# A change to a kernel

A Trainium2 kernel in raw Bass. Each change is traced through the code before it is run; then its result is given, and at the end why.

## The inputs

From the reference program:

~~~python
kernel_name = 'mk_audio_tower_d1_tok_audfeat512_r4_2a58a2'
~~~

The reference program's inputs, by name, type and shape:

~~~text
x: float32 [128, 750, 32]
L0_tok_W: float32 [512, 128]
L0_tok_b: float32 [128]
L0_attn_Wq: float32 [8, 128, 64]
L0_attn_Wk: float32 [8, 128, 64]
L0_attn_Wv: float32 [8, 128, 128]
L0_attn_Wlt: float32 [1024, 128]
L0_ffn_Wr: float32 [128, 8]
L0_ffn_br: float32 [8]
L0_ffn_W1: float32 [8, 128, 512]
L0_ffn_b1: float32 [8, 512]
L0_ffn_W2: float32 [8, 512, 128]
L0_ffn_b2: float32 [8, 128]
~~~

## The kernel

This version passes the check below. Parts that the changes do not touch are left out, as marked.

~~~python
from contextlib import ExitStack
import concourse.bass as bass
from concourse import mybir
ALU = mybir.AluOpType
ACT = mybir.ActivationFunctionType
F32 = mybir.dt.float32
F32R = mybir.dt.float32r
I32 = mybir.dt.int32
AX_X = mybir.AxisListType.X
P = 128
B, L, FEAT = 128, 750, 32
PATCH, STRIDE = 16, 8
S = (L - PATCH) // STRIDE + 1
D = 128
H, E = 8, 64
NE, FF = 8, 512
FC = FF // P
EPS = 1e-5
T = B * S
ROW = STRIDE * FEAT
NROW = S + 1
KC = ROW // P
GB = 4
NG = B // GB
GT = GB * S
HH = H // 2
UN = 2 * GB
WARM = 4
LAG_S, LAG_T, LAG_TK, LAG_M, LAG_V = 1, 2, 3, 4, 8
CT = 512
NCH = T // CT
RT = CT // P
# ... lines 33 to 39 stand in the diff
TT = 512
TR = TT // P
ROOM = T + TT
TILES = 2 * T // TT + NE - 1
SPARE_ROW = NE * ROOM
SPARE = NE - 1
SORTED_ROWS = SPARE_ROW + SPARE * TT
CEIL = -(-SPARE * TR * ROWW // D)
Y_ROWS = 2 * T + (NE + SPARE) * TT
EARLY = 12
WIDE = 32
BY_TENSOR = tuple(range(3, 23, 4))
TBANKS = 4
LOWS, HIGHS = 3, 2
HT = TT // 2
STAR = 5
HALVES = 7
UNITS = T // HT
PAIRED = 2 * HALVES
FULLS = TILES - STAR - HALVES
SEGS = 2 * NE
XRING = 6
WRING = 3
W1B = 2 * FF
WB = FC * 2 * D
SETUP = 9
REST = TILES - STAR
UNROLLED = 4 * XRING
HALF_TILES = tuple(STAR + 1 + 2 * i for i in range(HALVES))
READY = 9
BY_DVE = tuple(c for c in range(NCH) if c not in BY_TENSOR)
TABLE_SET = 9
assert 2 * T % TT == 0 and T % CT == 0 and GT <= 512 and HH * S == GT and H * S * D == S * H * D
def at_least(eng, sem, value):
    if isinstance(value, int) and value <= 0:
        return
    eng.wait_ge(sem, value)
def back(g, k, lag):
    k -= lag
    while k < 0:
        g, k = g - 1, k + UN
    return g, k
def rows_of_tile(n):
    return HT // P if isinstance(n, int) and n in HALF_TILES else TR
def results_sent(n):
    if isinstance(n, int):
        return 16 * sum(rows_of_tile(m) for m in range(n % 2, n + 1, 2))
    return None
SHORT = 16 * HALVES * (TR - HT // P)
def prepared(g, k):
    return UN * (g - 1) + k - 3 if isinstance(g, int) and g < WARM else -1
def exists(g):
    return not isinstance(g, int) or 0 <= g < NG
def build(nc, x, tok_w, tok_b, wq, wk, wv, wlt, wr, br, w1, b1, w2, b2, out):
    ax_dram = nc.dram_tensor("ax_scratch", (T * H * D,), F32, kind="Internal").ap()
    h_dram = nc.dram_tensor("h_scratch", (D, T), F32, kind="Internal").ap()
    sorted_dram = nc.dram_tensor("sorted_scratch", (SORTED_ROWS, ROWW), F32, kind="Internal").ap()
    y_dram = nc.dram_tensor("y_scratch", (Y_ROWS, D), F32, kind="Internal").ap()
    h_turns = h_dram.rearrange("d (r t) -> d r t", r=RT)
    ax_in = ax_dram.rearrange("(b f h i) -> b f h i", f=D, h=H, i=S)
    ax_rows = ax_dram.rearrange("(t c) -> t c", c=H * D)
    x_rows = x.rearrange("b l f -> b (l f)")
    with ExitStack() as ctx, nc.allow_non_contiguous_dma("biases once"):
        def sb(name, shape, dt=F32, stack=ctx):
            return stack.enter_context(nc.sbuf_tensor(name, shape, dt))
        def sem(name):
            return ctx.enter_context(nc.semaphore(name))
        ident = sb("ident", [P, P])
        center = sb("center", [P, P])
        average = sb("average", [P, 1])
        ones = sb("ones", [P, P])
        turnw = sb("turnw", [D, LW])
        before, wrc = turnw[:, 0:P], turnw[:, D:LW]
        closing = ExitStack()
        ylt = sb("ylt", [P, EARLY - 8, RT, D], stack=closing)
        closing.close()
        listing = ExitStack()
        holds = sb("holds", [1, NE, UNITS], stack=listing)
        past = sb("past", [1, REST, SEGS], stack=listing)
        jumps = sb("jumps", [1, REST, SEGS], stack=listing)
        ahead = sb("ahead", [1, REST], stack=listing)
        unit = sb("unit", [1, REST], stack=listing)
        behind = sb("behind", [1, FULLS], stack=listing)
        over = sb("over", [1, FULLS], stack=listing)
        twice = sb("twice", [1, FULLS], stack=listing)
        seg_end = sb("seg_end", [1, SEGS], stack=listing)
        jump = sb("jump", [1, SEGS], stack=listing)
        units = sb("units", [1, NE], stack=listing)
        pairs = sb("pairs", [1, NE], stack=listing)
        few = sb("few", [1, 3], stack=listing)
        odd, odd_by_half, split, whole, broken, odd_from, spare_from = (
            sb(n, [1, 1], stack=listing) for n in ("odd", "odd_by_half", "split", "whole", "broken", "odd_from", "spare_from"))
        listing.close()
        wlt_h = sb("wlt_h", [P, AC, D], F32R)
        wlt_l = sb("wlt_l", [P, AC, D], F32R)
        wlt_f = sb("wlt_f", [P, AC - HL, D])
        last = ExitStack()
        ywide = sb("ywide", [P, WIDE, RT, D], stack=last)
        last.close()
        w1s = sb("w1s", [D, NE, W1B], F32R)
        loading = ExitStack()
        w2room = sb("w2room", [P, NE, WB], stack=loading)
        loading.close()
        w2s = sb("w2s", [P, NE, WB], F32R)
        w2raw, w2split = (t[:].rearrange("p e (c h d) -> p e c h d", c=FC, h=2) for t in (w2room, w2s))
        b2T = sb("b2T", [D, NE])
        wrs = sb("wrs", [D, NE])
        brs = sb("brs", [P, NE])
        before_r = sb("before_r", [P, P], F32R)
        ones_r = sb("ones_r", [P, P], F32R)
        power = sb("power", [P, GB])
        rank = sb("rank", [P, RT, NE])
        hidden = ExitStack()
        hid_h = sb("hid_h", [P, FC, TT], F32R, stack=hidden)
        hid_l = sb("hid_l", [P, FC, TT], F32R, stack=hidden)
        hidden.close()
        arow0 = sb("arow0", [P, RT, H * D])
        raw = arow0[:].rearrange("p r n -> p (r n)")
        hch0 = sb("hch0", [D, CT])
        first = ExitStack()
        tokw = sb("tokw", [P, 2 * KC, D], stack=first)
        tokb = sb("tokb", [D, 1], stack=first)
        pair_h = sb("pair_h", [D, H, D], F32R, stack=first)
        pair_l = sb("pair_l", [D, H, D], F32R, stack=first)
        wv_h = sb("wv_h", [D, H, D], F32R, stack=first)
        wv_l = sb("wv_l", [D, H, D], F32R, stack=first)
        w1last_b = sb("w1last_b", [P, NE // 2 * FF], stack=first)
        xin = sb("xin", [NROW, 2, GB, ROW], stack=first)
        xT = sb("xT", [P, KC, GB, NROW], stack=first)
        hT = sb("hT", [D, GT], stack=first)
        sixes = sb("sixes", [S, GB, 6], stack=first)
        moments = sb("moments", [S, GB, 2], stack=first)
        varA = sb("varA", [S, GB], stack=first)
        rstdA = sb("rstdA", [S, GB], stack=first)
        xcent = sb("xcent", [S, GB, D], stack=first)
        xtok = sb("xtok", [S, GB, D], stack=first)
        xnT = sb("xnT", [D, 2, GT], stack=first)
        xn_h = sb("xn_h", [D, GT], F32R, stack=first)
        xn_l = sb("xn_l", [D, GT], F32R, stack=first)
        xtok_h = sb("xtok_h", [S, 2, GB, D], F32R, stack=first)
        xtok_l = sb("xtok_l", [S, 2, GB, D], F32R, stack=first)
        z = sb("z", [D, GB, H, S], stack=first)
        peak = sb("peak", [S, 2, HH], stack=first)
        cent = sb("cent", [S, 2, HH, S], stack=first)
        expo = sb("expo", [S, 2, HH, S], stack=first)
        total = sb("total", [S, 2, HH], stack=first)
        inv = sb("inv", [S, 2, HH], stack=first)
        prob = sb("prob", [S, 2, HH, S], stack=first)
        probT_h = sb("probT_h", [S, 2, HH, S], F32R, stack=first)
        probT_l = sb("probT_l", [S, 2, HH, S], F32R, stack=first)
        mix_room = w2s[:].rearrange("p e n -> p (e n)")
        mix_h, mix_l = (mix_room[:, j * H * GT:(j + 1) * H * GT].rearrange("d (h b i) -> d h b i", h=H, b=GB)
                        for j in (0, 1))
        sb("clear", [D, 2992], stack=first)
        val = sb("val", [D, 2, GB, HH, S], stack=first)
        hP = sb("hP", [D, RT, GT // RT], stack=first)
        w1last_a = w2room[:].rearrange("p e n -> p (e n)")[:, 2 * H * GT:2 * H * GT + NE // 2 * FF]
        w1last = (w1last_a, w1last_b[:])
        wv_raw = val[:].rearrange("d a b h i -> d (a b h i)")[:, 0:H * D].rearrange("d (h f) -> d h f", h=H)
        first.close()
        h1tok = sb("h1tok", [P, NT, D])
        padi = sb("padi", [1, NE], I32)
        whosei = sb("whosei", [1, TILES], I32)
        wherei = sb("wherei", [1, TILES], I32)
        fillers = sb("fillers", [1, 2, 2])
        real = sb("real", [1, 2, 2], I32)
        second = ExitStack()
        arow = [arow0, sb("arow1", [P, RT, H * D], stack=second)]
        hch = [hch0, sb("hch1", [D, CT], stack=second)]
# ... lines 209 to 214 stand in the diff
        lgraw = sb("lgraw", [P, RT, NE + 1], stack=second)
        lean = lgraw[:, :, NE]
        varB = sb("varB", [P, RT], stack=second)
        rstdB = sb("rstdB", [P, 2, RT], stack=second)
        shift = sb("shift", [P, 2, RT], stack=second)
        lg = sb("lg", [P, RT, NE], stack=second)
        eq = sb("eq", [P, RT, NE], stack=second)
        key = sb("key", [P, RT, NE], stack=second)
        one = sb("one", [P, 2, RT, NE], stack=second)
        mask_line = sb("mask_line", [P, 2 * RT, NE], F32R, stack=second)
        mask = mask_line[:, RT - 1:2 * RT - 1]
        upto = sb("upto", [P, RT, NE], F32R, stack=second)
        place = sb("place", [P, RT, NE], stack=second)
        top = sb("top", [P, 12, RT], stack=second)
        base = sb("base", [P, NE], stack=second)
        seat = sb("seat", [P, 2, RT, NE], stack=second)
        posf = sb("posf", [P, 2, RT], stack=second)
        posi = sb("posi", [P, 2, 2, RT], I32, stack=second)
        trow = sb("trow", [P, 2, 2, RT, ROWW], stack=second)
        blank = sb("blank", [P, 2, TR, ROWW], stack=second)
        spare_rows = h1tok[:, NT - CEIL:NT].rearrange("p n d -> p (n d)")[:, 0:SPARE * TR * ROWW].rearrange(
            "p (k r w) -> p k r w", k=SPARE, r=TR)
        ebase = sb("ebase", [P, NE], stack=second)
        held = sb("held", [1, NE], stack=second)
        thresholds = sb("thresholds", [1, UNITS], stack=second)
        len_line = sb("len_line", [1, 2 * SEGS], stack=second)
        seg_start = sb("seg_start", [1, SEGS + 1], stack=second)
        seg_step = sb("seg_step", [1, SEGS], stack=second)
        full_no = sb("full_no", [1, FULLS], stack=second)
        half_no = sb("half_no", [1, HALVES], stack=second)
        to_split = sb("to_split", [1, 3], stack=second)
        star_row = sb("star_row", [1, STAR], stack=second)
        star_who = sb("star_who", [1, STAR], stack=second)
        star = sb("star", [1, NE], stack=second)
        best = sb("best", [1, 2], stack=second)
        second.close()
        third = ExitStack()
        w1t = sb("w1t", [D, 2, W1B], F32R, stack=third)
        tin = sb("tin", [P, XRING, TR, ROWW], stack=third)
        w2t = sb("w2t", [P, WRING, WB], F32R, stack=third)
        x_both = sb("x_both", [D, 2, 2, TT], F32R, stack=third)
        x_h, x_l = x_both[:, :, 0], x_both[:, :, 1]
        yT = sb("yT", [D, 2, TT], stack=third)
        ytok = sb("ytok", [P, 2, TR, D], stack=third)
        third.close()
        fourth = ExitStack()
        sb("tile_room", [P, 2 * W1B + WRING * WB + XRING * TR * ROWW + 6 * TT + 2 * TR * D], stack=fourth)
        yearly = sb("yearly", [P, 8, RT, D], stack=fourth)
        early = [room[:, s] for room, n in ((yearly, 8), (ylt, EARLY - 8)) for s in range(n)]
        low_in = early + [ywide[:, s] for s in range(NCH - EARLY)]
        high_in = [ywide[:, s] for s in range(NCH - EARLY, WIDE)]
        high_in += early[0:NCH - len(high_in)]
        fourth.close()
        bank = [ctx.enter_context(nc.psum_tensor(f"bank{i}", [P, 512], F32))[:] for i in (0, 1)]
        pair_ps = ctx.enter_context(nc.psum_tensor("pair_ps", [P, 1024], F32))
        bank += [pair_ps[:, 0:512], pair_ps[:, 512:1024]]
        bank += [ctx.enter_context(nc.psum_tensor(f"bank{i}", [P, 512], F32))[:] for i in (4, 5, 6, 7)]
        front_ps, score_ps, probT_ps, mix_ps, val_ps = bank[0:2], bank[2:4], bank[4:6], bank[6], bank[7]
        opening_x, opening_z = ((front_ps[1], bank[2]), (bank[4], bank[5])), (front_ps[1], bank[2], bank[3], bank[4])
        turn_ps, proj_ps, count_ps = (bank[0], bank[1], bank[4], bank[7]), bank[6], bank[5]
        hl_ps = pair_ps[:].rearrange("p (a n) -> p a n", a=2)[:, :, 0:2 * LW].rearrange("p a (b w) -> p a b w", b=2)
        tok_ps = [hl_ps[:, r // 2, r % 2, 0:D] for r in range(RT)]
        xt_ps, hid_ps, y_ps, yt_ps = bank[0], (bank[1], bank[4], bank[7], bank[2]), (bank[6], bank[5]), bank[3]
        sum_ps = hid_ps
        ws_small, ws_tok, ws_qk, ws_v, ws_lt, ws_1 = (sem(n) for n in (
            "ws_small", "ws_tok", "ws_qk", "ws_v", "ws_lt", "ws_1"))
        ws_2 = [sem(f"ws_2_{e}") for e in range(NE)]
        cs = sem("cs")
        qkT_done, qkT_kept, pair_done, pair_kept = (sem(n) for n in ("qkT_done", "qkT_kept", "pair_done", "pair_kept"))
        split_v, split_lt, high_kept, low_kept, split_c = (sem(n) for n in (
            "split_v", "split_lt", "high_kept", "low_kept", "split_c"))
        ws_b1, ws_last, w1_based, ws_b2 = (sem(n) for n in ("ws_b1", "ws_last", "w1_based", "ws_b2"))
        x_in = [sem("x_in0"), sem("x_in1")]
        hp_kept = sem("hp_kept")
        xT_done, xT_kept, h_done, h_kept, h_out = (sem(n) for n in ("xT_done", "xT_kept", "h_done", "h_kept", "h_out"))
        htok_done, sixes_kept, moments_kept, var_kept, xcent_kept, rstd_kept, xtok_kept = (sem(n) for n in (
            "htok_done", "sixes_kept", "moments_kept", "var_kept", "xcent_kept", "rstd_kept", "xtok_kept"))
        xnT_kept, xnh_kept, xnl_kept, xn_done, xtokh_kept, xtokl_kept = (sem(n) for n in (
            "xnT_kept", "xnh_kept", "xnl_kept", "xn_done", "xtokh_kept", "xtokl_kept"))
        z_done, z_kept = sem("z_done"), sem("z_kept")
# ... lines 295 to 389 left out
        def _(sp):
# ... lines 391 to 402 left out
            def load_a(c, i, q):
                at_least(sp, aT_done, AC * (c - 1))
                if isinstance(c, int):
                    rows, cols = ax_rows[c * CT:(c + 1) * CT, :], h_turns[:, :, c * P:(c + 1) * P]
                else:
                    rows, cols = ax_rows[bass.ds(c * CT, CT), :], h_turns[:, :, bass.ds(c * P, P)]
# ... lines 409 to 417 left out
            def step(g, k, i, q):
# ... lines 419 to 423 left out
                if isinstance(g, int) and g == NG - 1 and k == 0:
                    sp.wait_ge(low_kept, NE)
                    for half in (0, 1):
                        sp.wait_ge(val_out[half], 16 * (CT // GT + 1))
# ... lines 428 to 515 left out
            def load_y(c, slot, first, landed):
                sp.dma_start(slot, y_dram[first + c * CT:first + (c + 1) * CT, :].rearrange("(p r) d -> p r d", p=P)
# ... lines 518 to 539 left out
        def _(pool):
# ... lines 541 to 646 left out
            for half in (0, 1):
                lay(pool.iota(trow[:, half, :, :, D:D + 1].bitcast(I32), pattern=[[-T, 2], [1, RT]],
                              base=T + (half - 2) * CT, channel_multiplier=RT))
# ... lines 650 to 717 left out
        def _(act):
# ... lines 719 to 809 left out
            def keep_aTh(c, j):
# ... lines 811 to 813 left out
                dst = aT_h[:, j % TURNS] if j < HL else aT_f[:, j - HL]
# ... lines 815 to 913 left out
            def send(c):
# ... lines 915 to 922 left out
                act.dma_start(out[c * CT:(c + 1) * CT, :].rearrange("(p r) d -> p r d", p=P), h1tok[:, c * RT:(c + 1) * RT]
# ... lines 924 to 928 left out
        def _(dve):
# ... lines 930 to 971 left out
            def split_rest(k):
# ... lines 973 to 980 left out
                if k == 2:
                    dve.wait_ge(split_lt, 1)
                    V.tensor_tensor(wlt_l[:], lt, wlt_h[:].bitcast(F32), ALU.subtract).then_inc(split_lt, 1)
                    V.tensor_copy(wlt_f[:], lt[:, HL:AC]).then_inc(split_lt, 1)
# ... lines 985 to 1103 left out
            def weigh(c, q):
# ... lines 1105 to 1115 left out
                V.tensor_scalar(mine, mine, 2 * CT, None, ALU.add)
# ... lines 1117 to 1131 left out
            for j in range(HL):
# ... lines 1133 to 1166 left out
            def chunk(c, i, q, more):
# ... lines 1168 to 1171 left out
                for j in range(AC):
                    if j == 4:
                        keep_var2(c)
                    if more and 0 < j < HL:
# ... lines 1176 to 1332 left out
        def _(pe):
# ... lines 1334 to 1460 left out
            def turn_a(c, j, q):
# ... lines 1462 to 1467 left out
                if j >= TURNS:
                    at_least(pe, aTl_kept, HL * c + j - TURNS + 1)
                elif j + TURNS < HL:
                    at_least(pe, aTl_kept, HL * (c - 1) + j + TURNS + 1)
# ... lines 1472 to 1476 left out
            def project(c, j):
# ... lines 1478 to 1481 left out
                if j >= HL:
                    mm(proj_ps[:], wlt_f[:, j - HL], aT_f[:, j - HL], start=False, stop=j == AC - 1).then_inc(proj_done, 1)
                    return
                at_least(pe, aTl_kept, HL * c + j + 1)
# ... lines 1486 to 1630 left out
~~~

## The check

Each version is built for the chip and then run in the instruction-level simulator with its race detector on. The run must end, and the outputs must be finite and agree with the reference within bounds. A version can fail by a data race, a semaphore race, a deadlock, NaN or inf, wrong values, a read of memory that it has not written, or a refusal by the build. The simulator fills memory that was never written with NaN and refuses most reads of bytes that still belong to an earlier tile.

## Change 1, to the kernel above

~~~diff
--- before.py
+++ after.py
@@ -33,7 +33,7 @@
 NT = T // P
 TURNS = 4
 LAG_P = 2
-HL = 6
+HL = 7
 AC = H * D // P
 LW = D + NE + 1
 ROWW = D + 2
@@ -209,6 +209,7 @@
         aT_h = sb("aT_h", [P, TURNS, CT], F32R, stack=second)
         aT_l = sb("aT_l", [P, TURNS, CT], F32R, stack=second)
         aT_f = sb("aT_f", [P, AC - HL, CT], stack=second)
+        sb("beside_tiles", [P, CT], stack=second)
         h1 = sb("h1", [D, 2, CT], stack=second)
         square = sb("square", [P, RT, D], stack=second)
         sb("behind_tiles", [P, 1072], stack=second)
~~~

### Trace

1. The diff, hunk by hunk.
   - `HL = 6` becomes 7. `AC = H * D // P` = 8 stays. HL shapes `wlt_f` and `aT_f`, and appears in `turn_a`, `project`, `keep_aTh`, `weigh`, `chunk` and `split_rest`.
   - `sb("beside_tiles", [P, CT])` adds 2048 B per partition after `aT_f` in `second`.

2. Does the `second` region keep its shape? `aT_f` was 2·512·4 = 4096 B and is now 2048 B. With `beside_tiles` the sum is again 4096 B, so `h1`, `square`, `behind_tiles` and what follows keep their offsets within `second`. The overlay of `third` on `second` is unchanged relative to its base.

3. Are the indices legal? `aT_f[:, j - HL]` and `wlt_f[:, j - HL]` are now used only for j = 7, at index 0 of extent 1. `V.tensor_copy(wlt_f[:], lt[:, HL:AC])` copies one slab of 128 into one. `wlt_h` and `wlt_l` hold all AC slabs, and `V.tensor_tensor(wlt_l[:], lt, ...)` fills all of them, so slab 6 is written before `project` uses it. Chunk 6 of `aT_h` lands in slot 6 % 4 = 2.

4. Does slot reuse stay ordered? For j = 6, `at_least(pe, aTl_kept, HL * c + j - TURNS + 1)` gives 7c + 3, meaning j = 2 has its low part kept, which was the last user of slot 2. For j = 0, 1, 2 the `elif` gives 7(c−1) + j + 5: at c = 1 that is 5, 6, 7, so j = 4, 5, 6 of chunk 0 are kept. For j = 3, 3 + 4 is not below 7: its previous user is j = 7 of the chunk before, which has no low part. For j = 7 the wait is 7c + 4, satisfied by j = 3. `project` for j = 6 waits 7c + 7, which is all seven low parts. The totals agree with HL increments per chunk.

5. Can the vector queue close a cycle? `if more and 0 < j < HL` now takes j = 6 too, but its body is left out, as is most of `weigh`. The printed lines show no cycle; nothing more can be claimed.

6. The other shrinking buffer is `wlt_f`, a permanent allocation: 2·128·4 = 1024 B becomes 512 B, and no pad replaces it. Everything after it moves down 512 B together. Which overlay crosses its end? `closing` and `listing` both start right after `turnw`, and so does `wlt_h`.
   - `ylt` is 4·4·128·4 = 8192 B, exactly `wlt_h` + `wlt_l` (4096 each). It stays clear of the end.
   - `listing` needs its bytes added up.

7. Sizes: S = 92, T = 11776, UNITS = 46, TILES = 53, REST = 48, FULLS = 41, SEGS = 16. `holds` 8·46·4 = 1472; `past` and `jumps` 3072 each, reaching 7616; `ahead` and `unit` 192 each, 8000; `behind`, `over`, `twice` 164 each, 8492; `seg_end` and `jump` 64 each, 8620; `units` and `pairs` 32 each, 8684; `few` 12, 8696; seven scalars of 4, 8724. That is without any alignment padding, which could only lengthen it.

8. Before, `wlt_f` ended at 8192 + 1024 = 9216, above 8724. Now it ends at 8704. At least 20 B spill over: the last five scalars, `split` through `spare_from`, with `odd` and `odd_by_half` ending at 8704. With 32-byte rounding the total is 9024, spilling more.

9. What lies there? After `last.close()` comes `w1s`, starting at 8704. So those scalars land on partition 0, expert 0, first columns of its first-layer weights. `w1s` is a resident table over NE experts, and `listing` can only be live after the projections have finished with `wlt_*`, while the tiles that need `w1s` follow. Would a later refill of `w1s` hide this? The filling lines are left out, but `ws_1`, `w1last` in the `first` region and `w1_based` point to filling well before the tile list.

10. Consequence: expert 0's weights for input row 0 become list values such as counts and row numbers instead of small weights. Expert 0's hidden units are then finite but wrong. A race against a star tile reading expert 0 while the list is built is also possible; those lines are left out. The bytes have been written, so NaN is not expected.

11. The turn and projection waits hold, and `second` is preserved. The spill of `listing` into `w1s` follows from arithmetic on printed shapes. The forecast is wrong values, with a data race the nearest alternative.

Verdict before the run: it gives wrong values (chance of passing: 14 in 100).

### Result

The version read memory that it had not written, or went out of bounds.

~~~text
RuntimeError: Attempt to read data for sbuf tensor w1s (id: 36) accessed memory that's potentially conflicting with
  - units (line 104, 
~~~

## Trying a fix

Steps 6 to 9 found this fault. With step 8's 32-byte rounding, `units` starts at 8704, exactly where `w1s` (id 36) now starts; the message, cut after line 104, names both. The missing 512 B must return before `last`, so `w1s` and `ywide` move together.

~~~diff
--- before.py
+++ after.py
@@ -134,4 +134,5 @@
         wlt_l = sb("wlt_l", [P, AC, D], F32R)
         wlt_f = sb("wlt_f", [P, AC - HL, D])
+        sb("below_w1s", [P, D])
         last = ExitStack()
         ywide = sb("ywide", [P, WIDE, RT, D], stack=last)
~~~

The pad moves `w1s` back to 9216, above the list's rounded end of 9024, and `ywide` starts there too. The space total returns to that of the passing kernel, and every later overlay regains its old address. The remaining risk is a second fault from the seventh low part: the left-out bodies in `chunk`, `weigh` and `keep_aTh` may order or count six parts. The printed waits use HL throughout, so passing is more likely than not. Chance of passing: 77 in 100.

The patched version passed the check.

The run confirms that 512 B above `wlt_f` cure the overlap, and that no left-out count fails with seven low parts; the patched version was not run on a chip. It adds no order and gives up only the bytes that the shrink freed. "must return before `last`" is too strong: by the printed sizes, a pad between `last.close()` and `w1s` also clears the list. "The printed waits use HL throughout" holds only for those on `aTl_kept`: `load_a` waits on `AC * (c - 1)`.

## Why change 1 failed

The deciding rule is the check's own: most reads of bytes that still belong to another tile are refused. Before the change, the longer `wlt_f` reached past the whole rounded list, so under its tail lay only `wlt_f`, not `w1s`. A chip would likely be harmed too (not run): both names address the same physical bytes on partition 0, so list values would stand in for expert 0's weights. That supposes that those weights are loaded before the list is written; the lines that would show it are left out.

The trace in hindsight. Steps 6 to 9 reached the cause. Step 10 went wrong. It argued "The bytes have been written, so NaN is not expected" and went on to wrong values, without testing the overlap against the check's sentence that the simulator "refuses most reads of bytes that still belong to an earlier tile". That refusal stops the run before any output is compared.

Step 8 was imprecise. Its unrounded count put only `split` through `spare_from` in `w1s`. Its 32-byte total was right, but the rounding was not carried through the list. Carried through, `behind`, `over` and `twice` take 192 B each, and `units`, `pairs`, `few` and all seven scalars fall at or beyond 8704. The shapes for that count are printed.

Step 1 has a slip that does not matter here: it places `HL` in `weigh`, but the printed `for j in range(HL):` stands at the level of `def weigh(c, q):`, and no printed line of `weigh` uses `HL`.

The race that step 10 raised is not shown by the message. The pad keeps the list and `w1s` apart, so that overlap is absent from the patched version. Its pass also bears out steps 2 to 4 and leaves no cycle of the kind that step 5 left open.

To carry over. When a constant shrinks a permanent buffer that covers a closed stack's buffers, add up both in rounded bytes and see which later buffer slides under the tail. Most reads of bytes that still belong to the other buffer of such an overlap are refused by this simulator before values are compared.
